# A change to a kernel

A Trainium2 kernel in raw Bass for eight cores. Each change is traced through the code before it is run; then its result is given, and at the end why.

## The inputs

From the reference program:

~~~python
kernel_name = 'mk_flamingo_gated_d1_seqx_r4_f24a72'
~~~

The reference program's inputs, by name, type and shape, before any split over the cores:

~~~text
x: float32 [32, 128, 512]
ctx_1024: float32 [32, 128, 256]
fside_BxSx2_0: float32 [32, 128, 2]
g_xattn: float32 [1]
g_ffn: float32 [1]
L0_xattn_Wq: float32 [512, 512]
L0_xattn_Wkv: float32 [256, 1024]
L0_xattn_Wout: float32 [512, 512]
L0_xattn_bout: float32 [512]
L0_ffn_w1: float32 [2048, 512]
L0_ffn_b1: float32 [2048]
L0_ffn_ln_g: float32 [2048]
L0_ffn_ln_b: float32 [2048]
L0_ffn_w2: float32 [512, 2048]
L0_ffn_b2: float32 [512]
~~~

## The kernel

This version passes the check below. Parts that the changes do not touch are left out, as marked.

~~~python
from contextlib import ExitStack
import numpy as np
import concourse.bass as bass
from concourse import mybir
F32 = mybir.dt.float32
F32R = mybir.dt.float32r
BF16 = mybir.dt.bfloat16
F16 = mybir.dt.float16
U32 = mybir.dt.uint32
ALU = mybir.AluOpType
ACT = mybir.ActivationFunctionType
AX_X = mybir.AxisListType.X
AX_XY = mybir.AxisListType.XY
P = 128
# ... lines 15 to 18 left out
ROUND = 1.5 * 2.0 ** 23
F16_BASE = 1536.0
ROUND_F16 = ROUND + 0x6600
# ... lines 22 to 28 left out
def at_least(eng, sem, value):
    if value > 0:
        eng.wait_ge(sem, value)
# ... lines 32 to 38 left out
def some(steps, n):
    for _ in range(n):
        if next(steps, 0) == 0:
            return
def build(nc, x, ctxT, pos, g_xattn, g_ffn, Wq, Wkv, Wout, bout, w1T_in, b1, ln_g, ln_b, w2T_in, b2, out):
    NT, S, D = x.shape
    KC = ctxT.shape[2]
    F = ln_g.shape[0]
    HD = D // HEADS
    assert S == P and HD == 16 and D == 512
    KD, KF = D // P, F // P
    NF = F // 512
# ... lines 51 to 54 left out
    NCH = 8
    HF = F // 2
    NW = 4
    CW = F * D // P // NW
    SOFTMAX_SCALE = float(1.0 / np.sqrt(np.float32(HD)))
    with ExitStack() as keep:
# ... lines 61 to 64 left out
        identf, identb, identh = sb("identf", [P, P]), sb("identb", [P, P], BF16), sb("identh", [P, P], F16)
# ... lines 66 to 69 left out
        w1T, w2T = sb("w1T", [P, KD, F], BF16), sb("w2T", [P, KF, D], BF16)
# ... lines 71 to 76 left out
        wsum, sw, inv_sw = sb("wsum", [P, 2 * NW]), sb("sw", [P, 2]), sb("inv_sw", [P, 2])
# ... lines 78 to 101 left out
        f1 = {n: sb(f"f1_{n}", [P, NT]) for n in ("neg_mu", "rstd", "amax", "ms", "rms", "clip", "scale", "mul",
                                                  "dq", "inv_dq")}
        f2 = {n: sb(f"f2_{n}", [P, NT]) for n in ("sum", "neg_mu", "var", "rstd", "ms", "rms", "clip", "scale",
                                                  "mul", "dq")}
        amax2, ssq2 = sb("amax2", [P, NT, 2]), sb("ssq2", [P, NT, 2])
# ... lines 107 to 110 left out
        rope_mem = sb("rope_mem", [P, 4, D])
        halves_mem = sb("halves_mem", [P, 4, D])
        pv_mem = sb("pv_mem", [P, 4, D])
        zqT_mem = sb("zqT_mem", [P, NT * KC * P])
        stage = [sb(f"stage{n}", [P, CW]) for n in range(NW)]
        raw_q, raw_o, raw_c = rope_mem, pv_mem, zqT_mem
        raw_kv = halves_mem[:, :, :].rearrange("p c n -> p (c n)").rearrange("p (c n) -> p c n", c=KC)
        rope_c = [rope_mem[:, n, :] for n in range(2)]
        rope_s = [rope_mem[:, 2 + n, :] for n in range(2)]
        roped = rope_c
        halves = [halves_mem[:, 2 * n:2 * n + 2, :].rearrange("p c n -> p (c n)").bitcast(F16)
                  .rearrange("p (h s d) -> p h s d", h=HEADS, s=4) for n in range(2)]
# ... lines 123 to 137 stand in the diff
        s_pos, s_ctx, s_gates, s_bout, s_b1, s_rows = (sem(n) for n in ("s_pos", "s_ctx", "s_gates", "s_bout", "s_b1",
                                                                        "s_rows"))
        s_x = [sem(f"s_xload{t}") for t in range(NT)]
        s_mat = [sem(f"s_mat{n}") for n in range(3)]
        s_load = [sem(f"s_load{q}") for q in range(2 * NW)]
# ... lines 143 to 150 left out
        s_tot, s_scale, s_round, s_tern = sem("s_tot"), sem("s_scale"), sem("s_round"), sem("s_tern")
        s_gbias, s_zero, s_one = sem("s_gbias"), sem("s_zero"), sem("s_one")
        s_ln1, s_rs1, s_xn, s_xb = sem("s_ln1"), sem("s_rs1"), sem("s_xn"), sem("s_xb")
        s_xTp, s_xTh, s_xTl, s_cTh, s_cTl = (sem(n) for n in ("s_xTp", "s_xTh", "s_xTl", "s_cTh", "s_cTl"))
# ... lines 155 to 157 left out
        s_S, s_max, s_nm, s_mTp, s_mT = (sem(n) for n in ("s_S", "s_max", "s_nm", "s_mTp", "s_mT"))
        s_ST, s_exp, s_PV, s_oT, s_oq = (sem(n) for n in ("s_ST", "s_exp", "s_PV", "s_oT", "s_oq"))
        s_rden, s_norm, s_aTp, s_aTh, s_aTl = (sem(n) for n in ("s_rden", "s_norm", "s_aTp", "s_aTh", "s_aTl"))
        s_o, s_x1 = sem("s_o"), sem("s_x1")
        s_ln2, s_rs2, s_x1n, s_amax1, s_q1, s_inv, s_hi3 = (sem(n) for n in ("s_ln2", "s_rs2", "s_x1n", "s_amax1",
                                                                            "s_q1", "s_inv", "s_hi3"))
        s_xq, s_xqTp, s_xqT, s_r3T, s_xb2 = (sem(n) for n in ("s_xq", "s_xqTp", "s_xqT", "s_r3T", "s_xb2"))
        s_h, s_silu, s_gelu, s_mu3, s_var3, s_rs3 = (sem(n) for n in ("s_h", "s_silu", "s_gelu", "s_mu3", "s_var3",
                                                                     "s_rs3"))
        s_z1, s_z, s_amax3, s_ssq, s_rms3, s_qz, s_dq2 = (sem(n) for n in ("s_z1", "s_z", "s_amax3", "s_ssq", "s_rms3",
                                                                          "s_qz", "s_dq2"))
        s_inv_sw = sem("s_inv_sw")
        s_zq, s_zqTp, s_zqT, s_y, s_out = ([sem("s_zq_pool"), sem("s_zq_dve")], sem("s_zqTp"), [sem("s_zqT_act"), sem("s_zqT_dve")],
# ... lines 171 to 173 left out
        def wait_sum(eng, q):
            act = q in BY_ACT
            eng.wait_ge(s_wsum[act], sum((p in BY_ACT) == act for p in range(q + 1)))
        def ternary_place(q):
            if q < NW:
                return w1T[:, q, :]
            m = (q - NW) * (KF // NW)
            return w2T[:, m:m + KF // NW, :].rearrange("p c n -> p (c n)")
        def integers(t, first, n):
            return t[:, first:first + n].bitcast(F16)[:, 0:2 * n:2]
        def lane(t, n):
            return t[:, n:n + 1]
        with nc.Block() as block:
            @block.sync
            def _(sp):
# ... lines 189 to 198 left out
                for q in range(NW):
                    sp.dma_start(stage[q][:, :], w1T_in[:, q, :]).then_inc(s_load[q], 16)
# ... lines 201 to 205 left out
                for n in range(NF):
                    sp.dma_start(b1f[32 * n:32 * n + 3, :],
                                 b1[512 * n:512 * n + 512].partition_broadcast(3)).then_inc(s_b1, 16)
                for q in range(NW, 2 * NW):
                    sp.wait_ge(s_tern, q - NW + 1)
                    sp.dma_start(stage[q - NW][:, :],
                                 w2T_in[:, q - NW, :]).then_inc(s_load[q], 16)
                for n, (dst, src) in enumerate(((g_row, ln_g), (b_row, ln_b))):
                    sp.wait_ge(s_tern, NW + 3 + n)
                    sp.dma_start(dst[:, :], src.partition_broadcast(P)).then_inc(s_rows, 16)
# ... lines 216 to 220 left out
            def _(pe):
                def split_terms(dst, hT, lT, Wh, Wl, cols, signal, lo_ready):
# ... lines 223 to 232 left out
                def rows_transposed(t):
# ... lines 234 to 239 left out
                    ins.then_inc(s_xTp, 1)
                def queries_keys(t):
# ... lines 242 to 244 left out
                    if t > 1:
                        pe.wait_ge(s_max, NCH * t)
# ... lines 247 to 267 left out
                def stack_chunk(t, n):
                    pe.wait_ge(s_qhi, 2 * t + n // 2 + 1)
                    pe.wait_ge(s_qlo, 2 * t + n // 2 + 1)
                    if n < 2:
                        pe.wait_ge(s_rope, 2 * t + 2)
                        if t == 1:
                            pe.wait_ge(s_max, NCH)
                    else:
                        pe.wait_ge(s_stc[n % 2], 2 * t + 1)
                    for m in range(8):
                        pair = 8 * (n % 2) + m
                        src = halves[n // 2][:, 2 * pair:2 * pair + 2, :, :].rearrange("p h s d -> p (h s d)")
                        ins = pe.transpose(bR[1 + n % 2][:, :].bitcast(F16)[:, P * m:P * m + P], src, identh[:, :])
                    ins.then_inc(s_stk, 1)
                def score_chunk(t, k):
# ... lines 283 to 285 left out
                    else:
                        pe.wait_ge(s_max, t * NCH + k - 1)
                    row = 64 * (k % 2)
                    for p in range(4):
                        pair = 4 * (k // 2) + p
                        ins = pe.matmul(bR[1 + k % 2][:, P * p:P * p + P], QT[t % 2][row:row + 64, pair, :],
                                        KT[t % 2][row:row + 64, pair, :], start=True, stop=True)
                    ins.then_inc(s_S, 1)
                def maxima_transposed(t):
                    pe.wait_ge(s_nm, 2 * t + 2)
                    pe.wait_ge(s_vs, t + 1)
                    pe.transpose(bR[3][:, :].bitcast(BF16)[:, 0:P],
                                 nm[:, :, :, :].rearrange("p a b h -> p (a b h)"), identb[:, :]).then_inc(s_mTp, 1)
                def shifted_chunk(t, k):
# ... lines 300 to 303 left out
                    at_least(pe, s_exp, t * NCH + k - 1)
                    row = 64 * (k % 2)
                    for p in range(4):
                        pair = 4 * (k // 2) + p
                        dst = bS[k % 2][:, P * p:P * p + P]
                        pe.matmul(dst, KT[t % 2][row:row + 64, pair, :], QT[t % 2][row:row + 64, pair, :], start=True,
                                  stop=False)
                        ins = pe.matmul(dst, sel[row:row + 64, 4 * k + p:4 * k + p + 1].broadcast_to([64, P]),
                                        mT[row:row + 64, :], start=False, stop=True)
                    ins.then_inc(s_ST, 1)
                def value_chunk(t, k):
                    pe.wait_ge(s_exp, t * NCH + k + 1)
                    if k == 0:
                        pe.wait_ge(s_vs, t + 1)
                        at_least(pe, s_x1, t)
                    if t == 0 and k == 0:
                        pe.wait_ge(s_rope, 4)
                    for p in range(4):
                        head = 8 * (k // 2) + 2 * p + k % 2
                        ins = pe.matmul(bO[k // 4][32 * p:32 * p + 32, P * (k % 4):P * (k % 4) + P],
# ... lines 324 to 326 left out
                def tokens_back(t, half):
                    pe.wait_ge(s_oT, 2 * t + half + 1)
                    for j in range(4):
                        ins = pe.transpose(bO[half][:, P * j:P * j + P], oT[half][:, P * j:P * j + P], identf[:, :])
                    ins.then_inc(s_oq, 1)
                def out_projection(t):
                    pe.wait_ge(s_norm, t + 1)
                    for j in range(KD):
                        ins = pe.transpose(bO[1][:, P * j:P * j + P], attn[:, P * j:P * j + P], identf[:, :])
# ... lines 336 to 340 left out
                    yield from split_terms(bO[0][:, :], [aTh[:, c, :] for c in range(KD)],
                                           [aTl[:, c, :] for c in range(KD)], Woh, Wol, slice(0, D), s_o, s_split[2:3])
                def total(n):
                    pe.wait_ge(s_xTl, (2, NT)[n])
                    if n == 1:
                        pe.wait_ge(s_r3T, 1)
                    for q in range(NW * n, NW * n + NW):
                        wait_sum(pe, q)
                        ins = pe.matmul(bR[0][:, n:n + 1], ones[:, :], wsum[:, q:q + 1], start=(q % NW == 0),
                                        stop=(q % NW == NW - 1))
                    ins.then_inc(s_tot, 1)
                def quantised_row(t):
                    pe.wait_ge(s_xq, t + 1)
                    at_least(pe, s_r3T, t)
                    if t < 2:
                        pe.wait_ge(s_xTl, NT)
                        pe.wait_ge(s_scale, t + 1)
# ... lines 358 to 364 stand in the diff
                                     identh[:, :])
                    pe.wait_ge(s_inv, t + 1)
                    pe.transpose(bQ[t][:, 256:256 + P], r3[:, :], identf[:, :]).then_inc(s_xqTp, 1)
                def hidden(t):
                    for n in range(NF):
                        if n == 0:
                            pe.wait_ge(s_xqT, t + 1)
                            pe.wait_ge(s_r3T, t + 1)
                            pe.wait_ge(s_b1s, 1)
                            pe.wait_ge(s_tern, NW)
                            pe.wait_ge(s_r3T, 2)
# ... lines 376 to 383 stand in the diff
                            ins = pe.matmul(dst[:, :], xqT[:, t % 2, kc, :], w1T[:, kc, 512 * n:512 * n + 512],
                                            start=False, stop=(kc == KD - 1))
                        ins.then_inc(s_h, 1)
# ... lines 387 to 399 stand in the diff
                    if half == 0:
                        pe.wait_ge(s_exp, NCH * NT)
                        pe.wait_ge(s_tern, 2 * NW)
                        at_least(pe, s_out, t - 1)
                    for m in range(8 * half, 8 * half + 8):
                        ins = pe.matmul(bS[t % 2][:, :], zqT[:, m, :], w2T[:, m, :], start=(m == 0),
                                        stop=(m == KF - 1))
                    if half == 1:
# ... lines 408 to 411 left out
                some(queries_first, 12)
                maxima_of_weights_transposed()
                some(queries_first, 4)
                maxima_of_weights_everywhere()
                some(queries_first, 99)
                some(values(0), 99)
# ... lines 418 to 422 left out
                queries_next = queries_keys(1)
                for k in range(4, NCH):
                    score_chunk(0, k)
# ... lines 426 to 431 stand in the diff
                    for k in range(NCH + 1):
                        if k < NCH:
                            shifted_chunk(b, k)
                        if k == 0 and on_r:
                            some(values(r), 99)
# ... lines 437 to 441 left out
                        if b in (0, 2) and k == 3:
                            total(b // 2)
                        if k == 4 and on_n:
# ... lines 445 to 450 stand in the diff
                    tokens_back(b, 0)
                    tokens_back(b, 1)
                    qk = queries_keys(n) if on_n else iter(())
# ... lines 454 to 460 stand in the diff
                    some(qk, 99)
# ... lines 462 to 479 stand in the diff
            def _(act):
                def fetch_table(func):
                    act.activation(table_probe[:, :], neg_half[:, :], func)
                def high_part(n, dst, raw):
                    act.wait_ge(s_mat[n], 16)
                    act.activation(dst[:, :, :], raw, ACT.Copy).then_inc(s_hi, 1)
                def chunk_sum(q):
                    act.wait_ge(s_load[q], 16)
                    at_least(act, s_wsum[1], BY_ACT.index(q) - 1)
                    act.activation(abs_junk[q % NW], stage[q % NW][:, :], ACT.Abs,
                                   accum_out=wsum[:, q:q + 1]).then_inc(s_wsum[1], 1)
                def ternary(q):
                    act.wait_ge(s_round, q + 1)
                    if q >= NW:
                        act.wait_ge(s_wsum[1], len(BY_ACT))
                    act.activation(ternary_place(q), stage[q % NW][:, :], ACT.Sign,
                                   bias=minus_round[:, 0:1]).then_inc(s_tern, 1)
                def rows_high(t):
                    act.wait_ge(s_xTp, t + 1)
                    at_least(act, s_o, t - 2)
                    at_least(act, s_q, t)
                    act.activation(xTh[:, :, :].rearrange("p c n -> p (c n)"), bR[0][:, :],
                                   ACT.Copy).then_inc(s_xTh, 1)
                def high_half(t, n):
                    act.wait_ge(s_zero, 2)
                    act.wait_ge(s_roped, 2 * t + n + 1)
                    at_least(act, s_stk, STK * (t - 1) + 2 * n + 2)
                    act.activation(halves[n][:, :, HI[n], :],
                                   roped[n].rearrange("p (h d) -> p h d", d=HD).unsqueeze(2)
                                   .broadcast_to([P, HEADS, 2, HD]), ACT.Copy).then_inc(s_qhi, 1)
                def values(t):
                    act.wait_ge(s_v, t + 1)
                    act.wait_ge(s_one, 2)
                    at_least(act, s_PV, NCH * (t - 1))
                    act.activation(v_sb[t % 2][:, :, 0:HD], bR[3][:, :].rearrange("p (h d) -> p h d", d=HD),
                                   ACT.Copy).then_inc(s_vs, 1)
                def stack_out(t, n):
                    act.wait_ge(s_stk, STK * t + n + 1)
                    at_least(act, s_ST, NCH * (t - 1))
                    act.activation((QT if n < 2 else KT)[t % 2][:, 0:8, :].rearrange("p c n -> p (c n)"),
                                   bR[1][:, :].bitcast(F16), ACT.Copy).then_inc(s_stc[0], 1)
                def exponential(t, k):
                    act.wait_ge(s_ST, t * NCH + k + 1)
                    at_least(act, s_PV, t * NCH + k - 1)
                    if t == 0 and k == 0:
                        act.wait_ge(s_split[2], 1)
                    act.activation(probs[k % 2], bS[k % 2][:, :], ACT.Exp,
                                   scale=e_scale[:, t:t + 1]).then_inc(s_exp, 1)
                def values_out(t, half):
                    act.wait_ge(s_PV, t * NCH + 4 * half + 4)
                    at_least(act, s_oq, 2 * (t - 1) + half + 1)
                    act.activation(oT[half], bO[half][:, :], ACT.Copy).then_inc(s_oT, 1)
                def attention_high(t):
                    act.wait_ge(s_aTp, t + 1)
                    act.wait_ge(s_q, min(t + 3, NT))
                    act.activation(aTh[:, :, :].rearrange("p c n -> p (c n)"), bO[1][:, :],
# ... lines 536 to 564 stand in the diff
                    act.activation(zqT[:, 0:8, :].rearrange("p c n -> p (c n)"), bR[1][:, :].bitcast(F16), ACT.Copy,
                                   bias=-F16_BASE).then_inc(s_zqT[0], 1)
                act.wait_ge(s_red, 1)
                act.activation(sinT[:, :, :, 1], red[:, :, :], ACT.Sin).then_inc(s_trig, 1)
                act.activation(sinT[:, :, :, 0], red[:, :, :], ACT.Sin, scale=-1.0).then_inc(s_trig, 1)
# ... lines 570 to 574 left out
                act.activation(cTh[:, :, :, :].rearrange("p t c n -> p (t c n)"), raw_c[:, :],
                               ACT.Copy).then_inc(s_cTh, 1)
# ... lines 577 to 589 left out
                act.wait_ge(s_b1f, 1)
                act.activation(b1s[:, :], b1f[:, :], ACT.Copy).then_inc(s_b1s, 1)
                high_half(1, 0)
                high_half(1, 1)
# ... lines 594 to 602 stand in the diff
                    values(b + 1)
                    exponential(b, 1)
                    stack_out(b + 1, 0)
                    exponential(b, 2)
                    if b == 1:
                        ternary(2)
                    stack_out(b + 1, 2)
                    exponential(b, 3)
                    if b == 1:
                        ternary(3)
# ... lines 613 to 616 left out
                    for k in range(5, NCH):
                        exponential(b, k)
                    values_out(b, 1)
                    if b != 1:
# ... lines 621 to 626 stand in the diff
                    if b == 1:
                        chunk_sum(5)
                        chunk_sum(7)
# ... lines 630 to 663 stand in the diff
                def inverse_root(step, dst, src, scale):
                    step.then(pool.tensor_scalar(dst, src, scale, EPS, ALU.mult, ALU.add))
                    step.then(pool.tensor_tensor(dst, dst, neg_half[:, :].broadcast_to(list(dst.shape)), ALU.pow))
                def rounded(q):
                    pool.wait_ge(s_scale, q // NW + 1)
                    if q % NW == 0:
                        wait_sum(pool, q + NW - 1)
                    pool.tensor_scalar(stage[q % NW][:, :], stage[q % NW][:, :], lane(sw, q // NW), ROUND, ALU.mult,
                                       ALU.add).then_inc(s_round, 1)
                def normalised(t):
                    at_least(pool, s_xTp, t - 1)
                    pool.tensor_scalar(xn[t % 2], rows[:, t, :], lane(neg_mu1, t), lane(rs1, t), ALU.add,
                                       ALU.mult).then_inc(s_xn, 1)
                def plus_bout(t):
                    pool.wait_ge(s_xn, t + 1)
                    pool.wait_ge(s_gbias, 1)
                    pool.tensor_tensor(rows[:, t, :], rows[:, t, :], bout_row[:, :], ALU.add).then_inc(s_xb, 1)
                def rotated(t, n):
                    pool.wait_ge(s_rope, 2 * t + n + 1)
                    pool.tensor_tensor(roped[n], rope_c[n], rope_s[n], ALU.add).then_inc(s_roped, 1)
# ... lines 684 to 689 left out
                def ffn_norms(t):
                    step = Steps(pool, s_rs2, RS2_STEPS * t)
                    pool.wait_ge(s_ln2, 2 * t + 2)
                    var, rstd, ms = mv2[:, t, 1:2], lane(f1["rstd"], t), lane(f1["ms"], t)
                    step.then(pool.tensor_scalar(lane(f1["neg_mu"], t), mv2[:, t, 0:1], -1.0, 1.0, ALU.mult, ALU.mult))
                    inverse_root(step, rstd, var, 1.0)
                    at_least(pool, s_xqTp, t)
                    pool.wait_ge(s_b1s, 1)
                    pool.wait_ge(s_x1, t + 1)
                    pool.tensor_scalar(x1n[:, :], rows[:, t, :], lane(f1["neg_mu"], t), rstd, ALU.add,
# ... lines 700 to 702 left out
                    inverse_root(step, lane(f1["rms"], t), ms, 1.0)
                def row_integers(t):
                    pool.wait_ge(s_q1, 3 * (t + 1))
                    pool.tensor_scalar(x1n[:, :], x1n[:, :], lane(f1["mul"], t), ROUND_F16, ALU.mult,
                                       ALU.add).then_inc(s_xq, 1)
                def plus_b2(t):
# ... lines 709 to 718 stand in the diff
                def hidden_rms(t):
                    pool.wait_ge(s_ssq, 2 * t + 2)
                    step = Steps(pool, s_rms3, RMS3_STEPS * t)
                    step.then(pool.tensor_tensor(lane(f2["ms"], t), ssq2[:, t, 0:1], ssq2[:, t, 1:2], ALU.add))
# ... lines 723 to 729 stand in the diff
                pool.affine_select(out=identf[:, :], in_=identf[:, :], compare_op=ALU.not_equal, fill=1.0, base=0,
                                   pattern=[[-1, P]], channel_multiplier=1).then_inc(s_ident, 1)
                for n in range(2):
                    pool.memset(v_sb[n][:, :, HD:2 * HD], 1.0).then_inc(s_one, 1)
# ... lines 734 to 773 left out
                for b in range(NT - 1):
                    if b in (0, 2):
                        for q in range(NW):
# ... lines 777 to 786 left out
                        plus_bout(b + 2)
                    if b >= 1:
                        plus_b2(b - 1)
# ... lines 790 to 810 stand in the diff
            def _(dve):
                def chunk_sum(q):
                    dve.wait_ge(s_load[q], 16)
                    dve.tensor_reduce(wsum[:, q:q + 1], stage[q % NW][:, :], AX_X, ALU.add,
                                      apply_absolute_value=True).then_inc(s_wsum[0], 1)
                def scale(n):
                    dve.wait_ge(s_tot, n + 1)
                    dve.tensor_scalar(lane(inv_sw, n), bR[0][:, n:n + 1], 1.0 / (F * D), CLIP, ALU.mult,
                                      ALU.max).then_inc(s_inv_sw, 1)
                    dve.wait_ge(s_inv_sw, n + 1)
                    dve.reciprocal(lane(sw, n), lane(inv_sw, n)).then_inc(s_scale, 1)
                def low_part(dst, src, hi, ready, count, signal):
                    dve.wait_ge(ready, count)
                    dve.tensor_tensor(dst, src, hi.bitcast(F32), ALU.subtract).then_inc(signal, 1)
                def flat(t):
                    return t[:, :, :].rearrange("p c n -> p (c n)")
                def rows_low(t):
                    low_part(flat(xTl), bR[0][:, :], flat(xTh), s_xTh, t + 1, s_xTl)
                def rotate(t, n):
# ... lines 830 to 833 left out
                    at_least(dve, s_qlo, 2 * (t - 1) + n + 1)
# ... lines 835 to 840 left out
                def stack_out(t, n):
                    dve.wait_ge(s_stk, STK * t + n + 1)
                    at_least(dve, s_ST, NCH * (t - 1))
                    dve.tensor_copy((QT if n < 2 else KT)[t % 2][:, 8:16, :].rearrange("p c n -> p (c n)"),
                                    bR[2][:, :].bitcast(F16)).then_inc(s_stc[1], 1)
                def maximum(t, k):
                    dve.wait_ge(s_S, t * NCH + k + 1)
                    dve.tensor_reduce(neg_max[:, 4 * k:4 * k + 4], bR[1 + k % 2][:, :].rearrange("p (a n) -> p a n", n=P),
                                      AX_X, ALU.max, negate=True).then_inc(s_max, 1)
                def maxima_cut(t):
                    twice = neg_max[:, :].unsqueeze(1).broadcast_to([P, 2, HEADS])
                    dve.wait_ge(s_max, NCH * (t + 1))
# ... lines 853 to 855 left out
                def maxima_out(t):
                    dve.wait_ge(s_mTp, t + 1)
                    at_least(dve, s_ST, NCH * t)
                    dve.tensor_copy(mT[:, :], bR[3][:, :].bitcast(BF16)[:, 0:P]).then_inc(s_mT, 1)
                def normalise(t):
                    for half in range(2):
                        dve.wait_ge(s_oq, 2 * t + half + 1)
                        dve.reciprocal(rden[:, 16 * half:16 * half + 16],
                                       bO[half][:, :].rearrange("p (g e) -> p g e", e=32)[:, :, HD]
                                       ).then_inc(s_rden, 1)
                    for half in range(2):
                        dve.wait_ge(s_rden, 2 * t + half + 1)
                        for o in range(2):
                            src = bO[half][:, :].rearrange("p (j o q e) -> p j o q e", j=2, o=2, q=4)[:, :, o, :, 0:HD]
                            den = rden[:, 16 * half:16 * half + 16].rearrange("p (j o q) -> p j o q", j=2,
                                                                              o=2)[:, :, o, :]
                            dst = attn[:, 256 * half:256 * half + 256].rearrange(
                                "p (j q o d) -> p j q o d", j=2, q=4, o=2)[:, :, :, o, :]
                            ins = dve.tensor_tensor(dst, src, den.unsqueeze(3).broadcast_to([P, 2, 4, HD]), ALU.mult)
                    ins.then_inc(s_norm, 1)
                def after_attention(t):
                    dve.wait_ge(s_o, t + 1)
                    dve.wait_ge(s_xb, t + 1)
                    dve.scalar_tensor_tensor(rows[:, t, :], bO[0][:, :], tgate[:, 0:1], rows[:, t, :], ALU.mult,
                                             ALU.add).then_inc(s_x1, 1)
                def ffn_statistics(t):
                    step = Steps(dve, s_ln2, 2 * t)
                    dve.wait_ge(s_x1, t + 1)
                    step.then(dve.bn_stats(st2[:, t, :], rows[:, t, :]))
                    dve.bn_aggr(mv2[:, t, :], st2[:, t, :]).then_inc(s_ln2, 1)
                def row_factors(t):
                    amax, clip, rec, mul, rms, dq, inv_dq = (lane(f1[n], t) for n in ("amax", "clip", "scale", "mul",
# ... lines 888 to 895 left out
                    dve.tensor_scalar(mul, rec, QMAX, rms, ALU.mult, ALU.mult).then_inc(s_q1, 1)
                    dve.tensor_scalar(dq, clip, lane(inv_sw, 0), 1.0 / QMAX, ALU.mult, ALU.mult).then_inc(s_hi3, 1)
# ... lines 898 to 900 left out
                    at_least(dve, s_xqTp, t)
                    dve.wait_ge(s_hi3, 3 * t + 2)
                    dve.tensor_single_scalar(parts[:, :, 0:3:2].bitcast(U32),
                                             inv_dq.unsqueeze(1).broadcast_to([P, NF, 2]).bitcast(U32), HIGH_BITS,
                                             ALU.bitwise_and).then_inc(s_hi3, 1)
                    dve.wait_ge(s_hi3, 3 * t + 3)
                    dve.tensor_tensor(parts[:, :, 1], inv_dq.broadcast_to([P, NF]), parts[:, :, 0],
                                      ALU.subtract).then_inc(s_inv, 1)
                def row_integers_out(t):
                    dve.wait_ge(s_xqTp, t + 1)
                    at_least(dve, s_h, NF * (t - 1))
                    dve.tensor_scalar(xqT[:, t % 2, :, :].rearrange("p c n -> p (c n)"),
                                      bQ[t][:, :].bitcast(F16)[:, 0:KD * P], F16_BASE, None,
                                      ALU.subtract).then_inc(s_xqT, 1)
                    dve.tensor_copy(r3T[:, t % 2, :], bQ[t][:, 256:256 + P]).then_inc(s_r3T, 1)
                def centred(t):
# ... lines 917 to 930 stand in the diff
                        cols = slice(HF * half, HF * half + HF)
                        dve.scalar_tensor_tensor(zt[:, cols], zt[:, cols], lane(f2["rstd"], t), b_row[:, cols],
                                                 ALU.mult, ALU.add).then_inc(s_z, 1)
                    for half in range(2):
                        dve.wait_ge(s_z, 2 * t + half + 1)
                        dve.tensor_reduce(amax2[:, t, half:half + 1], zt[:, HF * half:HF * half + HF], AX_X, ALU.max,
                                          apply_absolute_value=True).then_inc(s_amax3, 1)
                def hidden_factors(t):
                    clip, rec, mul, rms, dq = (lane(f2[n], t) for n in ("clip", "scale", "mul", "rms", "dq"))
                    dve.wait_ge(s_rms3, 3 * (t + 1))
                    dve.wait_ge(s_amax3, 2 * t + 2)
                    step = Steps(dve, s_qz, 4 * t)
                    step.then(dve.tensor_scalar(clip, amax2[:, t, 0:1], amax2[:, t, 1:2], rms, ALU.max, ALU.mult))
# ... lines 944 to 950 stand in the diff
                    dve.wait_ge(s_zqTp, 2 * t + 2)
                    at_least(dve, s_y, t)
                    dve.tensor_scalar(zqT[:, 8:16, :].rearrange("p c n -> p (c n)"), bR[2][:, :].bitcast(F16),
                                      F16_BASE, None, ALU.subtract).then_inc(s_zqT[1], 1)
                def result(t):
                    dve.wait_ge(s_y, t + 1)
                    dve.wait_ge(s_dq2, t + 1)
                    dve.wait_ge(s_xb2, t + 1)
                    dve.scalar_tensor_tensor(rows[:, t, :], bS[t % 2][:, :], lane(f2["dq"], t), rows[:, t, :],
                                             ALU.mult, ALU.add).then_inc(s_out, 1)
# ... lines 961 to 967 left out
                dve.tensor_copy(identh[:, :], identf[:, :]).then_inc(s_consts, 1)
# ... lines 969 to 981 left out
                for shift, dst in ((0.0, red), (float(np.pi / 2), redc)):
                    if shift == 0.0:
                        trig.then(dve.tensor_scalar(turn[:, :, :], ang[:, :, :], turns, ROUND, ALU.mult, ALU.add))
                    else:
                        trig.then(dve.tensor_scalar(turn[:, :, :], ang[:, :, :], shift, turns, ALU.add, ALU.mult))
                        trig.then(dve.tensor_scalar(turn[:, :, :], turn[:, :, :], ROUND, None, ALU.add))
                    trig.then(dve.tensor_scalar(turn[:, :, :], turn[:, :, :], ROUND, None, ALU.subtract))
                    trig.then(dve.scalar_tensor_tensor(dst[:, :, :], turn[:, :, :], -TWO_PI_HI, ang[:, :, :],
                                                       ALU.mult, ALU.add))
                    trig.then(dve.scalar_tensor_tensor(dst[:, :, :], turn[:, :, :], -TWO_PI_LO, dst[:, :, :],
                                                       ALU.mult, ALU.add))
                    if shift != 0.0:
                        trig.then(dve.tensor_scalar(dst[:, :, :], dst[:, :, :], shift, None, ALU.add))
                    lim = 3.1415925
                    trig.then(dve.tensor_scalar(dst[:, :, :], dst[:, :, :], lim, -lim, ALU.min, ALU.max))
                dve.sem_inc(s_red, 1)
                pick = Steps(dve, s_sel, 0)
                pick.then(dve.tensor_tensor(sel[:, :], identb[:, 0:32], identb[:, 32:64], ALU.add))
                pick.then(dve.tensor_tensor(sel[:, :], sel[:, :], identb[:, 64:96], ALU.add))
                pick.then(dve.tensor_tensor(sel[:, :], sel[:, :], identb[:, 96:128], ALU.add))
                pick.then(dve.tensor_copy(is_lo[:, :], sel[:, 2:3]))
                pick.then(dve.tensor_scalar(not_lo[:, :], sel[:, 2:3], -1.0, 1.0, ALU.mult, ALU.add))
# ... lines 1004 to 1049 left out
                for k in range(NCH):
# ... lines 1051 to 1058 left out
                dve.wait_ge(s_b1, 16 * NF)
# ... lines 1060 to 1065 left out
                dve.scalar_tensor_tensor(b1f[:, :], b1h[:, :], not_lo[:, 0:1], b1f[:, :], ALU.mult,
                                         ALU.add).then_inc(s_b1f, 1)
                def attention_low(t):
                    low_part(flat(aTl), bO[1][:, :], flat(aTh), s_aTh, t + 1, s_aTl)
                for b in range(NT - 1):
# ... lines 1071 to 1074 left out
                    if b in (0, 2):
                        scale(b // 2)
# ... lines 1077 to 1081 left out
                    for k in range(1, NCH):
# ... lines 1083 to 1095 left out
                    if b >= 1:
                        row_integers_out(b - 1)
                    if b == 1:
                        chunk_sum(6)
                dve.wait_ge(s_trig, 4)
                dve.wait_ge(s_inv_sw, 2)
# ... lines 1102 to 1129 stand in the diff
                integers_out(3)
                result(3)
CORES = 8
def kernel(x, ctx_1024, fside_BxSx2_0, g_xattn, g_ffn, L0_xattn_Wq, L0_xattn_Wkv, L0_xattn_Wout, L0_xattn_bout,
# ... lines 1134 to 1136 left out
    B, S, D = x.shape
    NT = B // CORES
    DC, F = ctx_1024.shape[2], L0_ffn_w1.shape[0]
# ... lines 1140 to 1142 left out
    weights = {
# ... lines 1144 to 1148 left out
        "in_w2T": whole(inner_on_partitions(np.asarray(L0_ffn_w2).T).reshape(P, 4, F // P // 4 * D)),
# ... lines 1150 to 1152 left out
    for core in range(CORES):
# ... lines 1154 to 1167 left out
~~~

## The check

Each version is built for the chip and then run in the instruction-level simulator with its race detector on. The run must end, and the outputs must be finite and agree with the reference within bounds. A version can fail by a data race, a semaphore race, a deadlock, NaN or inf, wrong values, a read of memory that it has not written, or a refusal by the build. The simulator fills memory that was never written with NaN and refuses most reads of bytes that still belong to an earlier tile.

## Change 1, to the kernel above

~~~diff
--- before.py
+++ after.py
@@ -123,15 +123,16 @@
         HI, LO = (slice(0, 3, 2), slice(0, 2)), (1, 2)
         probs = [pv_mem[:, n, :] for n in range(2)]
         oT = [pv_mem[:, 2 + n, :] for n in range(2)]
-        hid = [m[:, :, :].rearrange("p c n -> p (c n)") for m in (rope_mem, halves_mem)]
+        hid = [m[:, :, :].rearrange("p c n -> p (c n)") for m in (rope_mem, halves_mem)] + [m[:, :] for m in stage[0:2]]
         zqT = zqT_mem[:, :].bitcast(BF16).rearrange("p (c n) -> p c n", n=P)
-        z = stage[0:2]
+        z = [pv_mem[:, :, :].rearrange("p c n -> p (c n)")] + hid[0:3]
         abs_junk = [w2T[:, n * KF // NW:(n + 1) * KF // NW, :].rearrange("p c n -> p (c n)") for n in range(NW)]
         junk = xn_mem[:, :, :].rearrange("p c n -> p (c n)").bitcast(BF16)
         g_row, b_row = stage[2], stage[3]
         bank = [keep.enter_context(nc.psum_tensor(f"bank{n}", [P, 512], F32)) for n in range(8)]
         bS, bO, bR = bank[0:2], bank[2:4], bank[4:8]
-        bQ = [bR[0], bR[0], bR[1], bO[0]]
+        bQ = [bR[0], bR[0], bR[1], bR[1]]
+        bH = [bR[0], bR[3], bR[2]]
         q_bank, k_bank = ([pair[t == 1] for t in range(NT)] for pair in ((bR[1], bO[0]), (bR[2], bO[1])))
         NB = 2 + NT
         big_rows, big_all = bS[0], bS[1]
@@ -358,7 +359,7 @@
                     elif t == 2:
                         pe.wait_ge(s_max, NCH * NT)
                     else:
-                        pe.wait_ge(s_x1, NT)
+                        pe.wait_ge(s_xqT, 3)
                     src = integers(x1n, 0, D)
                     for j in range(KD):
                         pe.transpose(bQ[t][:, :].bitcast(F16)[:, P * j:P * j + P], src[:, P * j:P * j + P],
@@ -376,8 +377,10 @@
                             pe.wait_ge(s_scale, 2)
                         if n == 1:
                             pe.wait_ge(s_mT, NT)
-                        at_least(pe, s_silu, NF * t + n - 1)
-                        dst = bR[0] if n % 2 == 0 else bR[3]
+                        if n == 2:
+                            pe.wait_ge(s_max, NCH * NT)
+                        at_least(pe, s_silu, NF * t + n - 2)
+                        dst = bH[(NF * t + n) % 3]
                         pe.matmul(dst[:, :], r3T[32 * n:32 * n + 3, t % 2, :], b1s[32 * n:32 * n + 3, :], start=True,
                                   stop=False)
                         for kc in range(KD):
@@ -387,13 +390,13 @@
                         yield
                 def hidden_rows(t, half):
                     pe.wait_ge(s_zq[half], t + 1)
-                    pe.wait_ge(s_max, NCH * NT)
-                    pe.wait_ge(s_r3T, 3)
+                    pe.wait_ge(s_silu, NF * NT)
+                    pe.wait_ge(s_r3T, NT)
                     at_least(pe, s_zqT[half], t)
                     for j in range(8):
                         m = 8 * half + j
                         ins = pe.transpose(bR[1 + half][:, :].bitcast(F16)[:, P * j:P * j + P],
-                                           integers(z[t % 2], P * m, P), identh[:, :])
+                                           integers(z[t], P * m, P), identh[:, :])
                     ins.then_inc(s_zqTp, 1)
                 def ffn_out(t, half):
                     pe.wait_ge(s_zqT[half], t + 1)
@@ -426,6 +429,7 @@
                     some(queries_next, 3 if k > 5 else 0)
                 maxima_transposed(0)
                 some(queries_next, 99)
+                hidden_first = hidden(0)
                 for b in range(NT):
                     r, n = b + 1, b + 2
                     on_r, on_n = r < NT, n < NT
@@ -445,6 +449,10 @@
                             rows_transposed(n)
                         if on_r and k >= 3:
                             score_chunk(r, k - 3)
+                        if b == NT - 1 and k in (1, 2, 3):
+                            some(hidden_first, 1)
+                        if b == NT - 1 and k == 5:
+                            quantised_row(2)
                     if on_r:
                         score_chunk(r, 6)
                         score_chunk(r, 7)
@@ -454,7 +462,7 @@
                     outp = out_projection(b)
                     some(qk, 12)
                     if b == NT - 1:
-                        some(hidden(0), NF)
+                        some(hidden_first, 99)
                     some(outp, 1)
                     if on_r:
                         maxima_transposed(r)
@@ -462,18 +470,15 @@
                     some(outp, 99)
                     if b in (1, 2):
                         quantised_row(b - 1)
-                quantised_row(2)
                 some(hidden(1), NF)
+                hidden_third = hidden(2)
+                some(hidden_third, 2)
                 quantised_row(3)
-                some(hidden(2), NF)
+                some(hidden_third, 99)
                 some(hidden(3), NF)
-                hidden_rows(0, 0)
-                hidden_rows(0, 1)
                 for t in range(NT):
-                    if t != 1:
-                        later = 1 if t == 0 else t
-                        hidden_rows(later, 0)
-                        hidden_rows(later, 1)
+                    hidden_rows(t, 0)
+                    hidden_rows(t, 1)
                     ffn_out(t, 0)
                     ffn_out(t, 1)
             @block.scalar
@@ -536,29 +541,38 @@
                                    ACT.Copy).then_inc(s_aTh, 1)
                 def silu(t, n):
                     act.wait_ge(s_h, t * NF + n + 1)
-                    if n == 0:
-                        at_least(act, s_z1, t - 1)
+                    if n == 0 and t < 2:
                         act.wait_ge(s_qlo, 2 * NT)
                         act.wait_ge(s_stk, STK * NT)
-                    act.activation(hid[t % 2][:, 512 * n:512 * n + 512], (bR[0] if n % 2 == 0 else bR[3])[:, :],
+                    if n == 0 and t >= 2:
+                        act.wait_ge(s_tern, NW + t - 1)
+                    act.activation(hid[t][:, 512 * n:512 * n + 512], bH[(NF * t + n) % 3][:, :],
                                    ACT.Silu, scale=lane(f1["dq"], t)).then_inc(s_silu, 1)
                 def gelu(t):
                     act.wait_ge(s_silu, NF * (t + 1))
-                    act.activation(hid[t % 2], hid[t % 2], ACT.Gelu,
+                    act.activation(hid[t], hid[t], ACT.Gelu,
                                    accum_out=lane(f2["sum"], t)).then_inc(s_gelu, 1)
+                    act.wait_ge(s_gelu, t + 1)
+                    act.activation(lane(f2["neg_mu"], t), lane(f2["sum"], t), ACT.Copy,
+                                   scale=-1.0 / F).then_inc(s_mu3, 1)
+                def junk_free():
+                    act.wait_ge(s_xTp, NT)
+                    at_least(act, s_var3, junk_uses["variance"])
+                    at_least(act, s_ssq, junk_uses["squares"])
                 def variance(t):
                     act.wait_ge(s_mu3, t + 1)
-                    act.wait_ge(s_xTp, NT)
-                    at_least(act, s_var3, t)
-                    at_least(act, s_ssq, 2 * (t if t > 1 else 0))
-                    act.activation(junk, hid[t % 2], ACT.Square, bias=lane(f2["neg_mu"], t),
+                    junk_free()
+                    act.activation(junk, hid[t], ACT.Square, bias=lane(f2["neg_mu"], t),
                                    accum_out=lane(f2["var"], t)).then_inc(s_var3, 1)
-                def squares(t, half):
-                    act.wait_ge(s_z, 2 * t + half + 1)
-                    act.wait_ge(s_var3, max(t + 1, 2))
-                    at_least(act, s_ssq, 2 * t)
-                    act.activation(junk[:, HF * half:HF * half + HF], z[t % 2][:, HF * half:HF * half + HF], ACT.Square,
-                                   accum_out=ssq2[:, t, half:half + 1]).then_inc(s_ssq, 1)
+                    junk_uses["variance"] += 1
+                def squares(t):
+                    for half in range(2):
+                        act.wait_ge(s_z, 2 * t + half + 1)
+                        if half == 0:
+                            junk_free()
+                        act.activation(junk[:, HF * half:HF * half + HF], z[t][:, HF * half:HF * half + HF],
+                                       ACT.Square, accum_out=ssq2[:, t, half:half + 1]).then_inc(s_ssq, 1)
+                    junk_uses["squares"] += 2
                 def integers_out(t):
                     act.wait_ge(s_zqTp, 2 * t + 1)
                     at_least(act, s_y, t)
@@ -594,9 +608,7 @@
                 def silu_row(t):
                     for n in range(NF):
                         silu(t, n)
-                def squares_row(t):
-                    squares(t, 0)
-                    squares(t, 1)
+                junk_uses = {"variance": 0, "squares": 0}
                 for b in range(NT - 1):
                     on_n = b + 2 < NT
                     exponential(b, 0)
@@ -621,6 +633,9 @@
                         ternary(NW * b // 2)
                         ternary(NW * b // 2 + 1)
                     attention_high(b)
+                    if b == 2:
+                        ternary(NW + 2)
+                        ternary(NW + 3)
                     if on_n:
                         high_half(b + 2, 0)
                         high_half(b + 2, 1)
@@ -630,34 +645,32 @@
                 last = NT - 1
                 for k in range(NCH):
                     exponential(last, k)
-                    if k in (1, 3):
-                        ternary(NW + 2 + k // 2)
                     if k == 4:
                         values_out(last, 0)
                 values_out(last, 1)
                 silu(0, 0)
                 silu(0, 1)
+                silu(0, 2)
                 attention_high(last)
-                silu(0, 2)
                 silu(0, 3)
+                gelu(0)
+                variance(0)
                 silu_row(1)
-                gelu(0)
+                silu_row(2)
                 gelu(1)
-                variance(0)
                 variance(1)
-                silu_row(2)
-                squares_row(0)
-                squares_row(1)
+                gelu(2)
+                variance(2)
+                squares(0)
                 silu_row(3)
-                gelu(2)
                 integers_out(0)
                 gelu(3)
-                variance(2)
+                squares(1)
+                variance(3)
+                squares(2)
                 integers_out(1)
-                squares_row(2)
-                variance(3)
+                squares(3)
                 integers_out(2)
-                squares_row(3)
                 integers_out(3)
             @block.gpsimd
             def _(pool):
@@ -709,10 +722,6 @@
                     pool.wait_ge(s_x1n, t + 1)
                     pool.wait_ge(s_gbias, 2)
                     pool.tensor_tensor(rows[:, t, :], rows[:, t, :], b2_row[:, :], ALU.add).then_inc(s_xb2, 1)
-                def mean(t):
-                    pool.wait_ge(s_gelu, t + 1)
-                    pool.tensor_scalar(lane(f2["neg_mu"], t), lane(f2["sum"], t), -1.0 / F, 1.0, ALU.mult,
-                                       ALU.mult).then_inc(s_mu3, 1)
                 def inverse_deviation(t):
                     pool.wait_ge(s_var3, t + 1)
                     inverse_root(Steps(pool, s_rs3, 2 * t), lane(f2["rstd"], t), lane(f2["var"], t), 1.0 / F)
@@ -723,7 +732,7 @@
                     inverse_root(step, lane(f2["rms"], t), lane(f2["ms"], t), 1.0 / F)
                 def hidden_integers(t):
                     pool.wait_ge(s_qz, 4 * (t + 1))
-                    pool.tensor_scalar(z[t % 2][:, 0:HF], z[t % 2][:, 0:HF], lane(f2["mul"], t), ROUND_F16, ALU.mult,
+                    pool.tensor_scalar(z[t][:, 0:HF], z[t][:, 0:HF], lane(f2["mul"], t), ROUND_F16, ALU.mult,
                                        ALU.add).then_inc(s_zq[0], 1)
                 pool.memset(identf[:, :], 0.0).then_inc(s_ident, 1)
                 pool.wait_ge(s_ident, 1)
@@ -790,21 +799,18 @@
                 row_integers(2)
                 plus_b2(2)
                 ffn_norms(3)
-                mean(0)
-                mean(1)
                 row_integers(3)
                 inverse_deviation(0)
+                plus_b2(3)
+                hidden_rms(0)
                 inverse_deviation(1)
-                plus_b2(3)
-                for t in range(2):
-                    hidden_rms(t)
-                    hidden_integers(t)
-                mean(2)
-                mean(3)
+                hidden_integers(0)
                 inverse_deviation(2)
+                hidden_rms(1)
+                hidden_integers(1)
+                inverse_deviation(3)
                 hidden_rms(2)
                 hidden_integers(2)
-                inverse_deviation(3)
                 hidden_rms(3)
                 hidden_integers(3)
             @block.vector
@@ -917,14 +923,14 @@
                     dve.wait_ge(s_mu3, t + 1)
                     if t == 0:
                         dve.wait_ge(s_rows, 16 * 2)
-                    if t < 2:
-                        dve.wait_ge(s_tern, NW + t + 1)
-                    at_least(dve, s_zqTp, 2 * (t - 1))
-                    zt = z[t % 2]
-                    dve.scalar_tensor_tensor(zt[:, :], hid[t % 2], lane(f2["neg_mu"], t), g_row[:, :], ALU.add,
+                        dve.wait_ge(s_oq, 2 * NT)
+                    at_least(dve, s_var3, t)
+                    at_least(dve, s_z1, t)
+                    zt = z[t]
+                    dve.scalar_tensor_tensor(zt[:, :], hid[t], lane(f2["neg_mu"], t), g_row[:, :], ALU.add,
                                              ALU.mult).then_inc(s_z1, 1)
                 def normed(t):
-                    zt = z[t % 2]
+                    zt = z[t]
                     dve.wait_ge(s_z1, t + 1)
                     dve.wait_ge(s_rs3, 2 * t + 2)
                     for half in range(2):
@@ -944,7 +950,7 @@
                     step.then(dve.tensor_scalar(clip, clip, CLIP, None, ALU.max))
                     step.then(dve.reciprocal(rec, clip))
                     step.then(dve.tensor_scalar(mul, rec, QMAX, rms, ALU.mult, ALU.mult))
-                    dve.tensor_scalar(z[t % 2][:, HF:F], z[t % 2][:, HF:F], mul, ROUND_F16, ALU.mult,
+                    dve.tensor_scalar(z[t][:, HF:F], z[t][:, HF:F], mul, ROUND_F16, ALU.mult,
                                       ALU.add).then_inc(s_zq[1], 1)
                     dve.tensor_scalar(dq, clip, dq2_row[:, 0:1], 1.0 / QMAX, ALU.mult, ALU.mult).then_inc(s_dq2, 1)
                 def integers_out(t):
@@ -1102,28 +1108,28 @@
                 dve.tensor_tensor(dq2_row[:, :], inv_sw[:, 1:2], tgate[:, 1:2], ALU.mult)
                 last = NT - 1
                 row_factors(2)
+                row_integers_out(2)
                 normalise(last)
                 attention_low(last)
                 after_attention(last)
                 ffn_statistics(last)
-                row_integers_out(2)
+                centred(0)
                 row_factors(last)
-                centred(0)
-                centred(1)
                 row_integers_out(last)
                 normed(0)
+                centred(1)
+                centred(2)
+                hidden_factors(0)
                 normed(1)
-                hidden_factors(0)
+                integers_out(0)
+                normed(2)
+                result(0)
+                centred(3)
                 hidden_factors(1)
-                integers_out(0)
-                centred(2)
-                centred(3)
                 integers_out(1)
-                result(0)
-                normed(2)
+                normed(3)
                 result(1)
                 hidden_factors(2)
-                normed(3)
                 integers_out(2)
                 hidden_factors(3)
                 result(2)
~~~

### Trace

1. Hunks in order.
- `hid` becomes four buffers: rope_mem, halves_mem, stage[0], stage[1]. `z` becomes pv_mem, hid[0], hid[1], hid[2]. `bQ[3]` is bR[1]. The new `bH` rotates bR[0], bR[3], bR[2].
- `quantised_row(3)` waits on s_xqT 3. `hidden` waits on s_max 32 at n == 2 and on s_silu NF*t+n-2.
- `hidden_rows` waits on s_silu 16 and s_r3T 4 and reads z[t].
- PE order: three chunks of hidden(0) and quantised_row(2) move into the k loop of b = 3. hidden(2) is split round quantised_row(3). hidden_rows is no longer one row ahead.
- ACT: silu, gelu and variance use hid[t]. The mean moves to ACT. `junk_free` and `junk_uses` are new. ternary(6) and ternary(7) move to b = 2. The tail is reordered.
- Pool: `mean` is gone, hidden_integers uses z[t], and the tail is reordered.
- DVE: centred has new waits, z[t] is used throughout, and the tail is reordered.

2. Shapes. CW = 2048*512/128/4 = 2048 F32, so stage[0] and stage[1] hold one F = 2048 row. pv_mem is 4*512 = 2048. All entries are two-dimensional APs, and `z[t][:, 0:HF]` and `integers(z[t], P*m, P)` slice them as before. No new storage is made.

3. The bH rotation. Chunk i = 4t+n writes bank i%3. Its wait is s_silu >= i-2, so silu i-3 is done, and that is the previous user of the bank. i=3: bR[0], s_silu 1, silu(0,0). i=7: bR[3], s_silu 5, chunk 4. i=15: bR[0], s_silu 13, chunk 12. ACT issues the silus in order 0 to 15 and reads `bH[(NF * t + n) % 3]`, the same index. The rotation closes.

4. First uses of these banks in b = 3. Chunk 0 in bR[0] needs the last readers gone: `pe.wait_ge(s_r3T, 2)` covers row_integers_out(1), and s_scale 2 covers `scale(1)`. Chunk 1 in bR[3] waits for s_mT 4, the last maxima_out. Could chunk 2 in bR[2] meet a DVE maximum? The new s_max 32 covers all of them, and no score_chunk remains, since on_r is false. No conflict.

5. bR[1] for rows 2 and 3. quantised_row(2) waits for s_max 32, after the last DVE read of bR[1]. quantised_row(3) waits for s_xqT 3 and, by `at_least(pe, s_r3T, t)`, s_r3T 3, so both reads of row 2 are over. hidden_rows(0,0) writes bR[1] after s_r3T 4, and hidden_rows(0,1) writes bR[2] after s_silu 16, past chunk 14. For t >= 1, s_zqT[half] >= t guards both banks.

6. Can PE hang at k = 5 of b = 3? It needs s_xq 3 and s_inv 3. DVE row_factors(2) follows the b = 2 work, and Pool row_integers(2) needs only s_q1 9. DVE then enters row_integers_out(2), which wants s_xqTp 3 (given at k = 5) and s_h 4. The fourth chunk is issued at `some(hidden_first, 99)` after tokens_back(3), which waits for ACT's s_oT only. That chunk needs s_silu 1, and silu(0,0) follows values_out(3,1) with s_h 1 already there. DVE then reaches normalise(3), and s_norm 4 lets out_projection(3) start. ACT takes silu(0,0..2), whose chunks are issued, then attention_high(3). No cycle.

7. The xqT and r3T slots. Row 2 overwrites slot 0 after s_h 4, so hidden(0) has finished. Row 3 overwrites slot 1 after s_h 8; PE issues all of hidden(1) before quantised_row(3). x1n is rewritten for row 3 only after s_xqTp 3.

8. ternary(6) and ternary(7) now precede exponential(3,0). They need s_round 7 and 8 from Pool, hence s_scale 2, hence total(1) at b = 2, k = 3. That does not depend on exponential(3,·). The lines of Pool's rounding loop inside b = 2 are left out. The ternaries stand after attention_high(2), so row 2's projection does not need them either. g_row and b_row are loaded at s_tern 7 and 8, after their stages have been read.

9. stage[0] as hid[2]: silu(2,0) waits for s_tern 5, which is ternary(4), its last reader. silu(3,0) waits for 6, ternary(5), for stage[1]. The Pool rounding precedes each ternary through s_round. Closed.

10. pv_mem as z[0]: probs and oT live there. centred(0) waits for s_oq 8, the last tokens_back transposes. These come after s_oT 8, which comes after s_PV 32. PE completes in program order, so both kinds of reader are finished.

11. z[t] over hid[t-1]. centred(1) writes hid[0]: readers gelu(0), variance(0) and centred(0) are held by s_var3 >= 1 and s_z1 >= 1. centred(2): 2 and 2. centred(3) writes stage[0] after variance(2) and centred(2). The variances increment s_var3 in order 0 to 3, so each count names its row.

12. The mean on ACT. It waits for `s_gelu, t + 1`, so the accumulator output is complete, and writes neg_mu with scale -1/F. variance and centred wait for s_mu3 t+1. ACT is the only remaining incrementer, since all four Pool calls and the function are gone. Copy with a constant scale is legal.

13. junk. Variance(0) has counts 0,0; variance(1) waits var3 1; variance(2) waits 2; squares(0) waits var3 3; squares(1) waits ssq 2; variance(3) waits ssq 4; squares(2) waits var3 4, ssq 4; squares(3) waits ssq 6. The two halves inside one squares are disjoint. `junk_uses` is bound before the first call and only its items are changed. s_xTp 4 frees xn_mem.

14. Tail, first part. silu(2,2) needs PE past quantised_row(3): s_xq 4 from Pool, from row_factors(3), from centred(0), from s_mu3 1, which gelu(0) and the Copy gave before silu_row(1). squares(0) needs s_z 2, from normed(0), from s_rs3 2, from Pool inverse_deviation(0), which needs s_var3 1. normed(0) stands after row_integers_out(3), whose s_h 8 is met. silu_row(3) follows, and PE's chunk 15 wants s_silu 13, reachable.

15. Tail, second part. DVE's hidden_factors(0) needs s_rms3 3, and Pool's hidden_rms(0) needs s_ssq 2: met. centred(2) before it needs s_mu3 3 from gelu(2), which ACT issues ahead of squares(0). hidden_rows waits for s_silu 16, which needs nothing of DVE's integers_out(0). centred(3) needs gelu(3), after ACT integers_out(0), met by s_zqTp 1. squares(2) needs normed(2), before result(0). squares(3) needs normed(3), from s_rs3 8; Pool gives that after hidden_integers(1), which follows hidden_factors(1), which needs squares(1). integers_out(2) and (3) follow. All chains end.

16. Overwriting z by integers: Pool's half waits for s_qz 4(t+1), which lies behind s_rms3 and s_amax3, so squares and the maxima have read it. The DVE half stands behind the same waits. zqT halves wait for s_y t, and bS[t%2] for s_out t-1.

17. Weighing. No race, cycle or wrong bank follows from the printed lines. The riskiest new access is z[0] over pv_mem, closed by `dve.wait_ge(s_oq, 2 * NT)`; next is z[t] over hid[t-1], closed by `at_least(dve, s_var3, t)`. The left-out Pool lines in b = 2 leave a small doubt. The forecast is a pass.

Verdict before the run: it passes the check (chance of passing: 86 in 100).

### Result

The version passed the check. It also gave the right result on a Trainium2 chip.

## Why change 1 passed

A near version failed with a data race:

~~~text
RaceCondition: Single-core race (core 0)
WRITE(halves_mem) without proper synchronization with prior op READ(halves_mem) which is DVE instruction #224, but this WRITE is only synchronized with DVE instructions through #221.
[cut]
~~~

From that version to this one:

~~~diff
--- before.py
+++ after.py
@@ -926,4 +926,5 @@
                         dve.wait_ge(s_oq, 2 * NT)
                     at_least(dve, s_var3, t)
+                    at_least(dve, s_z1, t)
                     zt = z[t]
                     dve.scalar_tensor_tensor(zt[:, :], hid[t], lane(f2["neg_mu"], t), g_row[:, :], ALU.add,
~~~

The easiest place to break is the chain in which `centred(t)` overwrites what `centred(t-1)` read: `z = [pv_mem[...]] + hid[0:3]` makes z[t] the same bytes as hid[t-1]. At t = 2 the write goes to hid[1], which is halves_mem. Its readers are gelu(1) and variance(1) on ACT, and centred(1) on DVE.

`at_least(dve, s_var3, t)` asks for s_var3 2, which covers the ACT readers only. `at_least(dve, s_z1, t)` asks for s_z1 2, the increment that centred(1) makes on completing.

The near version lacks only that line. Its message reports a write of halves_mem against DVE read #224, with the write synchronised only through #221. The pair is centred(2) writing and centred(1) reading: z[2] is the only z in halves_mem, and centred(1) stands just before it. The count agrees, since the last `s_z` wait of `normed(0)` covers its second scaling, #221, and its two reductions #222 and #223 lie between that and centred(1), #224. For t = 1 and t = 3, the waits in `normed(0)` and `normed(2)` already cover s_z1 1 and 3.

The deciding rule comes from the message: a DVE write needs a wait or an explicit drain covering an earlier DVE read of the same bytes, and queue order is not accepted. The vector-engine page says the DRAIN does not make a same-engine read-after-write safe, but does not settle this write-after-read. The near version on a chip: not run.

The trace in hindsight. Step 11 decided it: it gives centred(2) the waits "2 and 2" and names centred(1)'s hazard class, both semaphores included.

Step 17 is false where it says z[t] over hid[t-1] is "closed by `at_least(dve, s_var3, t)`". The near version kept that line and raced; s_z1 2 is needed as well, since s_var3 counts ACT's variances.

Step 8 left Pool's rounding loop unseen. Step 16's "same waits" for the DVE half are printed at the head of `hidden_factors`; only the definition of `Steps`, which chains the instructions after them, is left out. The pass settles both doubts for the simulator, and the separate chip run gave the right result. The recounted bank, junk and s_h numbers hold.

To carry over. When a change chains buffers so that one row's output lands in the previous row's input, list every reader of those bytes, including the writing engine's own preceding instruction, and check that a semaphore wait or, for the writing engine's own, a wait or an explicit drain covers each one.
